# A change to a kernel

A Trainium2 kernel in raw Bass. Each change is traced through the code before it is run; then its result is given, and at the end why.

## The inputs

The reference program's inputs, by name, type and shape:

~~~text
L0_attn_hidden_states: float32 [4, 1024, 128]
L0_attn_Wq: float32 [128, 128]
L0_attn_bq: float32 [128]
L0_attn_Wk: float32 [8, 128]
L0_attn_Wv: float32 [8, 128]
L0_attn_bv: float32 [8]
L0_attn_Wo: float32 [128, 128]
L0_attn_bo: float32 [128]
L0_ffn_w_gate: int32 [384, 128]
L0_ffn_w_up: int32 [384, 128]
L0_ffn_w_down: int32 [128, 384]
L1_attn_Wq: float32 [128, 128]
L1_attn_bq: float32 [128]
L1_attn_Wk: float32 [128, 128]
L1_attn_bk: float32 [128]
L1_attn_Wv: float32 [128, 128]
L1_attn_bv: float32 [128]
L1_attn_Wo: float32 [128, 128]
L1_attn_bo: float32 [128]
L1_attn_beta: float32 [1]
L1_ffn_w_gate: int32 [384, 128]
L1_ffn_w_up: int32 [384, 128]
L1_ffn_w_down: int32 [128, 384]
~~~

## The kernel

This version passes the check below. Parts that the changes do not touch are left out, as marked.

~~~python
import numpy as np
import concourse.bass as bass
from concourse import mybir
from contextlib import ExitStack
F32 = mybir.dt.float32
BF16 = mybir.dt.bfloat16
I32 = mybir.dt.int32
ACT = mybir.ActivationFunctionType
ALU = mybir.AluOpType
AX = mybir.AxisListType
ds = bass.ds
B, T, D = 4, 1024, 128
P = 128
H0, HD = 16, 8
HID = 384
BLK = HID // P
NT = B * T // P
TPC = 4
CH = TPC * P
NC = B * T // CH
# ... lines 21 to 24 left out
HPG = H0 // HG
PAIRS = B * HG
UNITS = 2 * PAIRS
KT = T // P
GROUPS = KT * 2
A_STEPS = TPC * HPG
PROWS = 6 * HD
UP = 64
MROWS = 2
ARENA = 44 * CH
W_Q0, W_KV0, W_O0, W_Q1, W_K1, W_V1, W_O1 = range(7)
W_GATE, W_UP, W_DOWN = (7, 16), (10, 19), (13, 22)
NW = 25
def build(nc, x_in, wf_in, wi_in, vec_in, bo_in, out):
    ctx = ExitStack()
    with ctx:
        def sb(name, shape, dt=F32):
            return ctx.enter_context(nc.sbuf_tensor(name, shape, dt))
        def sem(name):
            return ctx.enter_context(nc.semaphore(name))
        q_near = nc.dram_tensor("q_near", [HD, 2, UNITS, HPG, CH], BF16, kind="Internal").ap()
        q_far = nc.dram_tensor("q_far", [HD, 2, UNITS, HPG, CH], BF16, kind="Internal").ap()
        k_near = nc.dram_tensor("k_near", [PAIRS, HD, 2, 2 * T], BF16, kind="Internal").ap()
        k_far = nc.dram_tensor("k_far", [PAIRS, HD, 2 * T], BF16, kind="Internal").ap()
        c_scr = nc.dram_tensor("c_scr", [PAIRS, 2, P, CH], F32, kind="Internal").ap()
        r_scr = nc.dram_tensor("r_scr", [PAIRS, 2, 4, 2, CH], F32, kind="Internal").ap()
        n_scr = nc.dram_tensor("n_scr", [PAIRS, P // HG, T], F32, kind="Internal").ap()
# ... lines 52 to 56 left out
        xres = sb("xres", [P, NT, D])
        xnT = sb("xnT", [P, B * T])
        wT = sb("wT", [P, NW, D])
# ... lines 60 to 63 left out
        ones_row = sb("ones_row", [MROWS, T], BF16)
        bo_b = sb("bo_b", [P, 2, D])
        cols = sb("cols", [P, 24])
        bq0c, kvbc, bq1c, bk1c, bv1c = (cols[:, n:n + 1] for n in range(5))
        bq1s, bk1s, be = (cols[:, n:n + 1] for n in range(5, 8))
# ... lines 69 to 76 left out
        probs = sb("probs", [P, 2, 4, CH])
        xn = probs[:, :, :, :].rearrange("p a b n -> p (a b n)").rearrange("p (n d) -> p n d", d=D)
        v_st = sb("v_st", [P, 2, KT, 2, 32])
        qa = sb("qa", [P, 2, HPG, CH], BF16)
        ka = sb("ka", [P, 2, T], BF16)
        qb = sb("qb", [P, 2, HPG, CH], BF16)
        kb = sb("kb", [P, 2, T], BF16)
        negmax = sb("negmax", [P, 2, 2, HPG, TPC])
        w_diff = sb("w_diff", [P, 2, D // 2])
        nm_turned = sb("nm_turned", [P, 2, 2, HPG * TPC])
        nm_parts = sb("nm_parts", [P, 2, 2, MROWS, HPG * TPC], BF16)
        ctx_raw = sb("ctx_raw", [P, 2, CH])
# ... lines 89 to 91 left out
        def carve(buffer, at):
            at = [at]
            def part(words):
                at[0] += words
                assert at[0] <= buffer.shape[-1], (at, buffer.shape)
                return buffer[:, at[0] - words:at[0]]
# ... lines 98 to 100 left out
        qf = part(NC * CH).rearrange("p (c t) -> p c t", c=NC)
        nat_words = part(NW * D)
        int_words = part(18 * D)
        w_int = int_words.bitcast(I32).rearrange("p (n d) -> p n d", d=D)
        kvT, k_rest = part(T), part(T)
        k_parts = part(3 * T // 2).bitcast(BF16).rearrange("p (n t) -> p n t", n=3)
        q_rest = part(2 * CH).rearrange("p (s t) -> p s t", s=2)
        q_parts = part(3 * CH).bitcast(BF16).rearrange("p (s n t) -> p s n t", s=2, n=3)
        kvT0 = qf[0:32, 2:4, :].rearrange("p c t -> p (c t)")
        k_parts0 = qf[0:32, 4:7, :].rearrange("p c t -> p (c t)").bitcast(BF16).rearrange("p (n t) -> p n t", n=3)
        k_rest0 = ctx_raw[0:32, :, :].rearrange("p u t -> p (u t)")
        y_sb = part(2 * CH).rearrange("p (s t) -> p s t", s=2)
        hid0 = nat_words[:, 0:2 * BLK * CH].rearrange("p (s n t) -> p s n t", s=2, n=BLK)
        silu0 = int_words[:, 0:2 * CH].rearrange("p (s t) -> p s t", s=2)
        up0 = part(2 * CH).rearrange("p (s t) -> p s t", s=2)
        spare = carve(xnT, 2 * T)
        ctx_in, rec_in = (spare(T)[0:P // HG].rearrange("p (u t) -> p u t", u=2) for _ in range(2))
        part = carve(arena, 0)
        def two(n=1):
            return part(2 * n * CH).rearrange("p (s n t) -> p s n t", s=2, n=n)[:, :, 0 if n == 1 else slice(0, n), :]
        hid1 = two(BLK)
        silu1, up1 = probs[:, 0, :, :], probs[:, 1, :, :]
# ... lines 123 to 130 stand in the diff
        def xnT1(b, n):
            at = b % 2 * T + n * CH
            return xnT[:, at:at + CH]
        ps = ctx.enter_context(nc.psum_tensor("ps", [P, 8, CH], F32))
        ident_ready = sem("ident_ready")
        consts_ready = sem("consts_ready")
        x_loaded = [sem(f"x_loaded{n}") for n in range(NC)]
        wf_loaded = [sem(f"wf_loaded{n}") for n in range(2)]
        wi_loaded = [sem(f"wi_loaded{n}") for n in range(2)]
        vec_loaded = sem("vec_loaded")
        bo_loaded = sem("bo_loaded")
        kb_ones = sem("kb_ones")
# ... lines 143 to 171 left out
        max_taken = sem("max_taken")
# ... lines 173 to 175 left out
        b_scores = sem("b_scores")
        exp_done = sem("exp_done")
        pv_done = sem("pv_done")
        ctx_taken = sem("ctx_taken")
        ctx_stored = [sem(f"ctx_stored{n}") for n in range(2)]
        sums_in = sem("sums_in")
        rsum_ready = sem("rsum_ready")
        rsum_stored = sem("rsum_stored")
        ctx_loaded = sem("ctx_loaded")
        ctx_n_ready = sem("ctx_n_ready")
        ctx_n_stored = sem("ctx_n_stored")
        gu_done = [sem(f"gu_done{n}") for n in range(2)]
        gu_taken = [sem(f"gu_taken{n}") for n in range(2)]
        h_ready = [sem(f"h_ready{n}") for n in range(2)]
# ... lines 190 to 196 stand in the diff
        xn1_ready = sem("xn1_ready")
        x1_turned = sem("x1_turned")
        xnT1_ready = sem("xnT1_ready")
        x1_biased = sem("x1_biased")
        qk1_done = sem("qk1_done")
        v1_done = sem("v1_done")
        sig_ready = sem("sig_ready")
        kv_ready = sem("kv_ready")
        scans = sem("scans")
        ones_ready = sem("ones_ready")
        pair_ready = sem("pair_ready")
        den_step = sem("den_step")
# ... lines 209 to 214 left out
        def wait(eng, s, count):
            if not isinstance(count, int) or count > 0:
                eng.wait_ge(s, count)
# ... lines 218 to 227 left out
        def order_a():
# ... lines 229 to 233 left out
            for n in range(UNITS * GROUPS):
                steps.append([None, None])
                for half in range(2):
                    u, at = divmod(n, GROUPS)
                    if u and (at, half) == (1, 0):
                        lo, hi = slots[a % 2]
                        old = ctx_bank[-1]
                        if abs(old - hi) == 1 and a < ALL_A:
                            ctx_bank.append(lo)
                            slots[a % 2], moved[u] = sorted((old, hi)), a
                        elif abs(old - lo) == 1 and a < ALL_A:
# ... lines 245 to 248 left out
                    elif a < ALL_A:
# ... lines 250 to 252 left out
            assert a == ALL_A and ctx_bank[-1] == LAST_CTX, ctx_bank
# ... lines 254 to 260 left out
            tt, h = divmod(s, HPG // 2)
            return HPG // 2 * part + h, tt
        def parts(b, tc):
            if (b, tc) == (B - 1, 1):
                return slice(0, TPC // 2), slice(TPC // 2, TPC)
            return (slice(0, TPC),)
        def is_first(b):
            return isinstance(b, int) and b == 0
        def y_bank(part):
            return ONES_BANK if part == slice(0, TPC // 2) else Y_BANK
        def is_last(b):
            return isinstance(b, int) and b == B - 1
# ... lines 273 to 285 stand in the diff
            src, parts = nm_turned[:, par, part, :], nm_parts[:, par, part, :, :]
            eng.wait_ge(negmax_turned, j + 1)
            wait(eng, m_in[par][part], 16 * M_LOADS * (u // 2))
            ops.tensor_copy(parts[:, 0, :], src).then_inc(nm_step, 1)
            eng.wait_ge(nm_step, MROWS * j + 1)
            ops.tensor_tensor(parts[:, 1, :], src, parts[:, 0, :], ALU.subtract).then_inc(nm_step, 1)
        def split_q(eng, c, step):
            s = c % 2
            parts = q_parts[:, s, :, :]
            if step == 0:
                eng.wait_ge(q_f32, c + 1)
                for g in range(HG):
                    wait(eng, q_stored[s][g], 64 * (c // 2))
            wait(eng, q_step, 4 * c + step)
            if step in (0, 2):
                dst, src = parts[:, step // 2, :], (qf[:, c, :], q_rest[:, s, :])[step // 2]
                copy = nc.scalar.copy if c >= SPLIT_FROM else nc.vector.tensor_copy
                copy(dst, src).then_inc(q_step, 1)
            else:
                dst, src, part = ((q_rest[:, s, :], qf[:, c, :], parts[:, 0, :]),
                                  (parts[:, 2, :], q_rest[:, s, :], parts[:, 1, :]))[step // 2]
                subtract = nc.gpsimd.tensor_tensor if c >= SPLIT_FROM else nc.vector.tensor_tensor
                subtract(dst, src, part, ALU.subtract).then_inc(q_step, 1)
        def split_k(eng, n, step):
            src, parts, rest = ((kvT0, k_parts0, k_rest0), (kvT, k_parts, k_rest))[n]
# ... lines 311 to 313 left out
            if step in (0, 2):
                copy = (nc.vector.tensor_copy, nc.scalar.copy)[n]
                copy(parts[:, 1 + step // 2, :], (src, rest)[step // 2][:, :]).then_inc(k_split[n], 1)
            else:
                dst, a, b = ((rest[:, :], src[:, :], parts[:, 1, :]),
# ... lines 319 to 321 left out
        def store_q(eng, c, g):
            b, tc = divmod(c, 2)
            rows = slice(HPG * HD * g, HPG * HD * (g + 1))
            eng.wait_ge(q_step, 4 * c + 4)
            u = 2 * (HG * b + g) + tc
            for scr, j, m in ((q_near, 0, 0), (q_near, 1, 1), (q_far, 0, 0), (q_far, 1, 2)):
                dst = scr[:, j, u, :, :].rearrange("d h t -> h d t")
                eng.dma_start(dst, q_parts[rows, tc, m, :]).then_inc(q_stored[tc][g], 16)
        @block.sync
        def _(sp):
            for c in range(NC):
                sp.dma_start(xres[:, c * TPC:(c + 1) * TPC, :],
                             x_in.rearrange("b t d -> (b t) d")[c * CH:(c + 1) * CH, :]
                             .rearrange("(n p) d -> p n d", p=P)).then_inc(x_loaded[c], 16)
            def store_k(b, g, stored):
                rows = k_parts[32 * b:32 * b + HD, :, :] if b else k_parts0[0:HD, :, :]
                near = rows[:, 1:3, :].rearrange("p n t -> p (n t)").unsqueeze(1).broadcast_to([HD, 2, 2 * T])
                sp.dma_start(k_near[HG * b + g, :, :, :], near).then_inc(stored, 16)
                sp.dma_start(k_far[HG * b + g, :, :], rows[:, 0:2, :].rearrange("p n t -> p (n t)")).then_inc(stored, 16)
            def stacks(q_dst, k_dst, low, i, par):
                qn = qn_rd[:, ds(2 * i + par, 1), :].broadcast_to([2 * HD, 2, HPG * CH])
# ... lines 343 to 350 left out
            def load_a(i, par):
                u = 2 * i + par
                moves = stacks(qa, ka, UP, i, par)
                wait(sp, a_scores, A_STEPS * (u - 1))
                for dst, src in moves:
                    sp.dma_start(dst, src).then_inc(a_in[par], 16)
            def load_b(i, par):
                u = 2 * i + par
                moves = stacks(qb, kb, 0, i, par)
                wait(sp, pv_done, GROUPS * (u - 1))
                for dst, src in moves:
                    sp.dma_start(dst, src).then_inc(b_in[par], 16)
# ... lines 363 to 366 left out
            def load_m(i, par, part):
                j = 2 * (2 * i + par) + part
                sp.wait_ge(nm_step, MROWS * (j + 1))
                for p in range(MROWS):
                    for blk in range(MBLK):
                        dst = qb[PROWS + p:PROWS + p + 1, par, :, :].rearrange("p h (n b c) -> p (h n) b c", b=MBLK, c=32)
                        at = 32 * blk
                        sp.dma_start(dst[:, HALF_A * part:HALF_A * (part + 1), blk, :],
                                     nm_parts[at:at + HALF_A, par, part, p, :]).then_inc(m_in[par][part], 16)
# ... lines 376 to 380 left out
            def load_sums(p):
                src = c_scr[ds(p, 1), :, :, :]
                src = bass.AP(tensor=c_scr.tensor, offset=src.offset + 16 * CH,
                              ap=[[32 * CH, 8], [64, 16], [1, 64]])
                address(sp, src)
                for n in range(2):
                    sp.wait_ge(ctx_stored[n], 16 * (p + 1))
                sp.dma_start(sums[:, :], src).then_inc(sums_in, 16)
# ... lines 389 to 393 left out
            def load_ctx(p):
                moves = []
                for par in range(2):
                    for s in range(2):
                        rows = slice(32 * s, 32 * s + 32)
                        moves.append((ctx_in[rows, par, :], c_rd[ds(p, 1), par, :, 8 * s:8 * s + 8, :].squeeze(0)))
                        moves.append((rec_in[rows, par, :], r_scr[ds(p, 1), par, :, s, :].squeeze(0).unsqueeze(1)
                                      .broadcast_to([4, HD, CH])))
                address(sp, *(src for _, src in moves))
                sp.wait_ge(rsum_stored, 16 * (p + 1))
                wait(sp, ctx_n_stored, 16 * p)
                for dst, src in moves:
                    sp.dma_start(dst, src).then_inc(ctx_loaded, 16)
# ... lines 407 to 412 left out
            for par in range(2):
                sp.dma_start(kb[PROWS:PROWS + MROWS, par, :], ones_row[:, :]).then_inc(kb_ones, 16)
# ... lines 415 to 442 left out
                load_m(0, 0, c - 4)
            sp.wait_ge(q_stored[0][1], 64)
            load_a(1, 0)
            for c in range(STORED_FIRST, NC):
                for g in range(HG):
                    store_q(sp, c, g)
            sp.wait_ge(k_stored[1], 32 * (B - 1) * HG)
            for tc in range(2):
                for g in range(HG):
                    sp.wait_ge(q_stored[tc][g], 64 * B)
            def load_cn(b):
                src = n_scr[ds(2 * b, 2)].rearrange("i r t -> (i r) t")
# ... lines 455 to 462 stand in the diff
                if not is_first(i):
                    store_ctx(i - 1, 1)
                    load_b(i, 1)
                    load_v(i, 1)
                    load_m(i, 0, 1)
                    load_sums(i - 1)
                load_m(i, 1, 0)
                if not is_first(i):
                    store_rsum(i - 1)
                    load_ctx(i - 1)
                if not last:
                    load_a(i + 1, 1)
                if last:
                    load_cn(0)
                store_ctx(i, 0)
                if not last:
# ... lines 479 to 483 left out
                if not last:
# ... lines 485 to 488 left out
            def store(b, tc):
                dst = out[ds(b, 1), tc * CH:(tc + 1) * CH, :].squeeze(0).rearrange("(n p) d -> p n d", p=P)
# ... lines 491 to 507 left out
        def add_y0(pool, c):
            pool.wait_ge(y_taken, c + 1)
            pool.wait_ge((xn_ready, xn_late)[c // XN_LATE], TPC * (c % XN_LATE + 1))
            tiles = xres[:, TPC * c:TPC * (c + 1), :]
            nc.gpsimd.tensor_tensor(tiles, tiles, y_sb[:, c % 2, :].rearrange("p (n d) -> p n d", d=D),
                                    ALU.add).then_inc(x_added[0], 1)
        @block.gpsimd
        def _(pool):
# ... lines 516 to 555 left out
            def bias_x(c):
                pool.wait_ge(bo_loaded, 16)
                pool.wait_ge(x_added[0], c + 1)
                tiles = xres[:, TPC * c:TPC * (c + 1), :]
                nc.gpsimd.tensor_tensor(tiles, tiles, bo_b[:, 0, :].unsqueeze(1).broadcast_to([P, TPC, D]),
# ... lines 561 to 593 left out
            def bias_x1(b):
                pool.wait_ge(proj_added, 2 * b + 2)
                for n in range(2):
                    nc.gpsimd.tensor_tensor(xres[:, ds(bt * b + TPC * n, TPC), :], x1[:, TPC * n:TPC * n + TPC, :],
                                            bo_b[:, 1, :].unsqueeze(1).broadcast_to([P, TPC, D]),
# ... lines 599 to 623 left out
        def _(act):
            act.dma_start(wT[:, 0:W_O0, :], wf_in[:, 0:W_O0, :]).then_inc(wf_loaded[0], 16)
# ... lines 626 to 628 left out
            def silu_and_up(layer, n, at, act_g, up):
                slot = n % GU_SLOTS[layer]
                wait(act, h_ready[layer], n + 1 - GU_SLOTS[layer])
                for r in range(2):
                    act.wait_ge(gu_done[layer], 2 * n + r + 1)
                    src = ps[:, gu_bank(layer, 2 * at + r), :]
                    if r == 0:
                        nc.scalar.activation(act_g[:, slot, :], src, ACT.Silu).then_inc(gu_taken[layer], 1)
                    else:
                        nc.scalar.copy(up[:, slot, :], src).then_inc(gu_taken[layer], 1)
            def take_xnT0(c):
                act.wait_ge(x_turned, c + 1)
                nc.scalar.copy(xnT[:, c * CH:(c + 1) * CH], ps[:, 2 + c % 2, :]).then_inc(xnT_ready, 1)
# ... lines 642 to 645 left out
            def take_kv(n):
                for h in range(2):
                    act.wait_ge(kv_proj[n], h + 1)
                    rows, dst = ((slice(0, 32), kvT0), (slice(0, P), kvT))[n]
                    nc.scalar.activation(dst[:, h * CH:(h + 1) * CH], ps[rows, h, :], ACT.Identity,
                                         bias=kvbc[rows, :]).then_inc(kvT_ready[n], 1)
            def take_q(c):
                act.wait_ge(q_proj, c + 1)
                nc.scalar.activation(qf[:, c, :], ps[:, q_bank(c), :], ACT.Identity, bias=bq0c,
                                     scale=Q_SCALE).then_inc(q_f32, 1)
            def take_y0(c):
                act.wait_ge(y_done[0], c + 1)
                wait(act, x_added[0], c - 1)
                nc.scalar.copy(y_sb[:, c % 2, :], ps[:, CTX_BANK, :]).then_inc(y_taken, 1)
# ... lines 660 to 668 left out
            act.dma_start(wT[:, W_O0:7, :], wf_in[:, W_O0:7, :]).then_inc(wf_loaded[1], 16)
# ... lines 670 to 700 left out
            nc.scalar.activation(be, be, ACT.Exp).then_inc(be_exp, 1)
            def normalise1(b):
                act.wait_ge(ln_step, LN_STEPS * (b + 1))
                wait(act, x1_turned, 2 * b)
                for t in range(bt):
                    nc.scalar.activation(xn1[:, t, :], x1[:, t, :], ACT.Identity, bias=nmr[:, t:t + 1],
                                         scale=rstd[:, t:t + 1]).then_inc(xn1_ready, 1)
            def take_xnT1(b):
                for n in range(2):
                    act.wait_ge(x1_turned, 2 * b + n + 1)
                    nc.scalar.copy(xnT1(b, n), ps[:, turn_bank(b, n), :]).then_inc(xnT1_ready, 1)
            def load_table(func):
                nc.scalar.activation(table[:, :], table[:, :], func)
            def take_ctx(i, par):
                u = 2 * i + par
                act.wait_ge(pv_done, GROUPS * (u + 1))
                wait(act, ctx_stored[par], 16 * i)
                nc.scalar.copy(ctx_raw[:, par, :], ps[:, ctx_bank[u], :]).then_inc(ctx_taken, 1)
            def exps(i):
                for g in range(2 * GROUPS):
                    n = 2 * GROUPS * i + g
                    wait(act, pv_done, n - 1)
                    if is_first(i) and g == 1:
                        take_y0(NC - 1)
# ... lines 725 to 735 stand in the diff
            take_ctx(PAIRS - 1, 1)
            def heads(b, tc):
                c = 2 * b + tc
                act.wait_ge(qk1_done, 2 * c + 1)
                wait(act, num_step, 3 * (c - 1))
                src = ps[:, QK_BANKS[2 * tc], :]
                nc.scalar.activation(s_q[:, tc, :], src, ACT.Sigmoid, bias=q_bias, scale=be).then_inc(sig_ready, 1)
                nc.scalar.activation(s_qn[:, tc, :], src, ACT.Sigmoid, bias=nq_bias, scale=nbe).then_inc(sig_ready, 1)
                act.wait_ge(qk1_done, 2 * c + 2)
                wait(act, scans, 3 * (c - 1))
                src = ps[:, QK_BANKS[2 * tc + 1], :]
                nc.scalar.activation(s_k[:, tc, :], src, ACT.Sigmoid, bias=k_bias, scale=be).then_inc(sig_ready, 1)
                nc.scalar.activation(s_kn[:, tc, :], src, ACT.Sigmoid, bias=nk_bias, scale=nbe).then_inc(sig_ready, 1)
            def mix(b):
# ... lines 750 to 756 left out
                for at in range(2 * BLK):
                    silu_and_up(1, 2 * BLK * b + at, at, silu1, up1)
                    if at == BLK - 1 and not is_first(b) and not is_last(b):
# ... lines 760 to 764 left out
        def _(dve):
            nc.vector.memset(table[:, :], 0.0)
            nc.vector.memset(negmax[:, :, :, :, :], 0.0).then_inc(negmax_zero, 1)
            def inverse_root(r, v, t, s, n):
                nc.vector.tensor_scalar(r.bitcast(I32), v.bitcast(I32), -0.5, ROOT_GUESS, ALU.mult, ALU.add
                                        ).then_inc(s, 1)
                for k in range(NEWTON):
                    at = n + 3 * k
                    dve.wait_ge(s, at + 1)
                    nc.vector.tensor_tensor(t, r, r, ALU.mult).then_inc(s, 1)
                    dve.wait_ge(s, at + 2)
                    nc.vector.scalar_tensor_tensor(out=t, in0=t, scalar=-0.5, in1=v, op0=ALU.mult,
                                                   op1=ALU.mult).then_inc(s, 1)
                    dve.wait_ge(s, at + 3)
# ... lines 779 to 793 left out
            def deviations0(n):
                lo, hi = LN_GROUPS[n]
                at = 2 * (hi - lo) + 1
                dve.wait_ge(stats_step[n], at)
                inverse_root(rstd[:, lo:hi], vare[:, lo:hi], tmp32[:, lo:hi], stats_step[n], at)
# ... lines 799 to 802 left out
            def cast_weights(n):
                dve.wait_ge(wi_loaded[n], 16)
                nc.vector.tensor_scalar(wT[:, 7 + 9 * n:16 + 9 * n, :], w_int[:, 9 * n:9 * n + 9, :], W_SCALE, None,
                                        ALU.mult).then_inc(w_cast, 1)
            def subtract_pairs():
                dve.wait_ge(wf_loaded[1], 16)
                for n, s in enumerate((W_Q1, W_K1)):
                    v = wT[:, s, :].rearrange("p (h e) -> p h e", e=2)
# ... lines 811 to 835 left out
            for h in range(2):
                dve.wait_ge(v_turned, h + 1)
                src = ps[:, 5 + h, :].rearrange("p (k b c) -> p b k c", b=B, c=32)[:, :, :, HD:2 * HD]
                for s in range(2):
                    for g in range(HG):
                        nc.vector.tensor_copy(v_all[:, g:PAIRS:HG, 4 * h:4 * h + 4, s, HD * s:HD * s + HD],
                                              src).then_inc(v_all_ready, 1)
            def max_step(a):
# ... lines 844 to 848 left out
                nc.vector.tensor_reduce(negmax[:, par, h // (HPG // 2), h % (HPG // 2), tt:tt + 1], ps[:, lo:hi + 1, :], AX.XY,
                                        ALU.max, negate=True).then_inc(max_taken, 1)
            def turn_max(j):
                u, part = divmod(j, 2)
                par = u % 2
                dve.wait_ge(max_taken, HALF_A * (j + 1))
# ... lines 855 to 871 left out
            def maxima(i):
                for g in range(2 * GROUPS):
                    for a in a_steps(2 * GROUPS * i + g):
# ... lines 875 to 877 left out
                        elif a == ALL_A - 1:
# ... lines 879 to 886 left out
            nc.vector.tensor_tensor(dk_b, bk1c, bk1s, ALU.subtract).then_inc(be_step, 1)
            dve.wait_ge(be_step, 2)
            nc.vector.tensor_tensor(q_bias, dq_b, be, ALU.mult).then_inc(be_step, 1)
            nc.vector.tensor_tensor(k_bias, dk_b, be, ALU.mult).then_inc(be_step, 1)
            nc.vector.tensor_scalar(nbe, be, -1.0, None, ALU.mult).then_inc(be_step, 1)
            dve.wait_ge(be_step, 4)
            nc.vector.tensor_scalar(nq_bias, q_bias, -1.0, None, ALU.mult).then_inc(be_step, 1)
            nc.vector.tensor_scalar(nk_bias, k_bias, -1.0, None, ALU.mult).then_inc(be_step, 1)
            def add_proj(b, n):
                if n == 0:
                    wait(dve, xn1_ready, bt * b)
                    wait(dve, x1_biased, 2 * b)
# ... lines 899 to 905 stand in the diff
                for t in range(TPC * n, TPC * n + TPC):
                    nc.vector.bn_stats(stats1[:, t, :], x1[:, t, :]).then_inc(bn_step, 1)
            def statistics(b):
                dve.wait_ge(bn_step, bt * (b + 1))
                for t in range(bt):
                    nc.vector.bn_aggr(mv1[:, t, :], stats1[:, t, :]).then_inc(ln_step, 1)
                dve.wait_ge(ln_step, LN_STEPS * b + bt)
                nc.vector.tensor_scalar(vare[:, 0:bt], mv1[:, :, 1], EPS, None, ALU.add).then_inc(ln_step, 1)
            def normalise(b):
                dve.wait_ge(ln_step, LN_STEPS * b + bt + 1)
                inverse_root(rstd[:, 0:bt], vare[:, 0:bt], tmp32[:, 0:bt], ln_step, LN_STEPS * b + bt + 1)
                nc.vector.scalar_tensor_tensor(out=nmr[:, 0:bt], in0=mv1[:, :, 0], scalar=-1.0, in1=rstd[:, 0:bt],
                                               op0=ALU.mult, op1=ALU.mult).then_inc(ln_step, 1)
            def first_input(b):
                for t in range(bt):
                    nc.vector.tensor_scalar(xn1[:, t, :], x1[:, t, :], mv1[:, t, 0:1], rstd[:, t:t + 1],
                                            ALU.subtract, ALU.mult).then_inc(xn1_ready, 1)
            def first_copies():
                for n in range(2):
                    dve.wait_ge(x1_turned, n + 1)
                    nc.vector.tensor_copy(xnT1(0, n), ps[:, turn_bank(0, n), :]).then_inc(xnT1_ready, 1)
            def products(b, tc):
# ... lines 928 to 930 left out
                for dst, k in ((kv, s_k), (kvn, s_kn)):
                    nc.vector.scalar_tensor_tensor(out=dst[:, tc, :], in0=ps[:, 2, :], scalar=bv1c,
                                                   in1=k[:, tc, :], op0=ALU.add, op1=ALU.mult
                                                   ).then_inc(kv_ready, 1)
            def running_sums(b, tc):
                c = 2 * b + tc
                dve.wait_ge(kv_ready, 2 * c + 2)
# ... lines 938 to 940 left out
                for n, (dst, k) in enumerate(((c_k, s_k), (c_kv, kv), (c_kvn, kvn))):
                    start = 0.0 if tc == 0 else dst[:, 0, CH - 1:CH]
                    nc.vector.tensor_tensor_scan(dst[:, tc, :], ps[:, ONES_BANK, :], k[:, tc, :], start,
                                                 ALU.mult, ALU.add).then_inc(scans, 1)
            def invert(b, tc):
                c = 2 * b + tc
                dve.wait_ge(den_done, c + 1)
                nc.vector.reciprocal(p4[:, tc, :], ps[:, DEN_BANK, :]).then_inc(rden_ready, 1)
# ... lines 949 to 954 left out
            def add_y1(tc, b):
                wait(dve, out_stored[tc], 16 * b)
                dve.wait_ge(x1_biased, 2 * b + 2)
                for part in parts(b, tc):
                    at = bt * b + TPC * tc
                    dve.wait_ge(y_done[1], 2 * b + tc + 1 + part.start // 2)
                    nc.vector.tensor_tensor(result[:, tc, part, :], xres[:, at + part.start:at + part.stop, :],
                                            ps[:, y_bank(part), :].rearrange("p (n d) -> p n d", d=D)[:, part, :],
                                            ALU.add).then_inc(x_added[1], 1)
            for n in range(2):
                add_proj(0, n)
                tile_sums(0, n)
# ... lines 967 to 977 stand in the diff
            dve.wait_ge(exp_done, 4 * UNITS * GROUPS)
            nc.vector.memset(ps[:, ONES_BANK, :], 1.0).then_inc(ones_ready, 1)
            dve.wait_ge(ones_ready, 1)
            def mix(b):
                if is_last(b):
                    add_y1(0, b - 1)
                products(b, 0)
                running_sums(b, 0)
                if is_first(b):
                    invert_sums(PAIRS - 1)
                else:
                    add_y1(1, b - 1)
# ... lines 990 to 1008 left out
        def _(pe):
            def turn(dst, src):
                return nc.tensor.transpose(dst, src, ident[:, :])
            pe.wait_ge(ident_ready, 2)
            for n in range(WARM_UP):
                nc.tensor.matmul(ps[:, CTX_BANK, 0:P], ident[:, :], ident[:, :], start=True, stop=True)
            def gate_or_up(layer, n, at, rhs):
                k, r = at // 2 % BLK, at % 2
                wait(pe, gu_taken[layer], n + 1 - GU_BANKS[layer])
                nc.tensor.matmul(ps[:, gu_bank(layer, at), :], wT[:, (W_GATE, W_UP)[r][layer] + k, :], rhs,
                                 start=True, stop=True).then_inc(gu_done[layer], 1)
            def gates0(c):
                for n in range(2 * BLK * c, 2 * BLK * (c + 1)):
                    gate_or_up(0, n, n % (4 * BLK), xnT[:, c * CH:(c + 1) * CH])
            def down0(c, t):
# ... lines 1024 to 1026 left out
                for k in range(BLK):
                    last = nc.tensor.matmul(ps[:, CTX_BANK, t * D:(t + 1) * D], hid0[:, c % 2, k, t * P:(t + 1) * P],
                                            wT[:, W_DOWN[0] + k, :], start=(k == 0), stop=(k == BLK - 1))
                if t == TPC - 1:
                    last.then_inc(y_done[0], 1)
            def project_kv(n):
                for h in range(2):
                    for b in range((1, B)[n]):
                        last = nc.tensor.matmul(ps[32 * b:32 * b + 32, h, :], wT[:, W_KV0, 0:32],
                                                xnT[:, b * T + h * CH:b * T + (h + 1) * CH], start=True, stop=True)
                    last.then_inc(kv_proj[n], 1)
            def project_q(c):
                nc.tensor.matmul(ps[:, q_bank(c), :], wT[:, W_Q0, :], xnT[:, c * CH:(c + 1) * CH],
                                 start=True, stop=True).then_inc(q_proj, 1)
            def turn_v():
                pe.wait_ge(kvT_ready[1], 2)
                pe.wait_ge(gu_taken[0], 2 * BLK * SPLIT_FROM)
                for h in range(2):
                    for n in range(4):
                        k = 4 * h + n
                        last = turn(ps[:, 5 + h, n * P:(n + 1) * P], kvT[:, k * P:(k + 1) * P])
                    last.then_inc(v_turned, 1)
            def piece0(m):
                c, r = divmod(m + 2 * BLK, 2 * BLK + TPC)
                c += SPLIT_FROM
                if r < 2 * BLK:
                    n = 2 * BLK * c + r
                    gate_or_up(0, n, n % (4 * BLK), xnT[:, c * CH:(c + 1) * CH])
                else:
                    down0(c - 1, r - 2 * BLK)
            def turn_xn0(c):
                pe.wait_ge((xn_ready, xn_late)[c // XN_LATE], TPC * (c % XN_LATE + 1))
                wait(pe, xnT_ready, c - 1)
                for n in range(TPC):
                    last = turn(ps[:, 2 + c % 2, n * P:(n + 1) * P], xn[:, TPC * c + n, :])
                last.then_inc(x_turned, 1)
            for c in range(EARLY):
                turn_xn0(c)
            pe.wait_ge(wf_loaded[0], 16)
# ... lines 1066 to 1078 left out
            gates0(EARLY)
            for c in range(2 * EARLY, NC):
                turn_xn0(c)
            pe.wait_ge(xnT_ready, NC)
            pe.wait_ge(kvT_ready[0], 2)
            project_kv(1)
            for t in range(TPC):
                down0(1, t)
            turn_v()
            for c in range(EARLY, NC):
                if c in (3, 4):
                    pe.wait_ge(v_all_ready, 4 * (c - 2))
                wait(pe, q_f32, c - 2 if c > 4 else 0)
# ... lines 1092 to 1119 stand in the diff
                h, tt = head_and_tile(s)
                rows = slice(UP, UP + PROWS)
                if half == 0:
                    if s == 0:
                        pe.wait_ge(a_in[par], A_LOADS * (loads + 1))
                    wait(pe, max_taken, a - 1)
                    if a in old_ctx:
                        pe.wait_ge(ctx_taken, old_ctx[a])
                if a < START_A and half == 1:
                    if s == 0:
                        pe.wait_ge(b_in[par], B_LOADS)
                    rows, q, k = slice(0, PROWS), qb, kb
                else:
                    q, k = qa, ka
                mm = nc.tensor.matmul(ps[:, a_banks[a][half], :], q[rows, par, h, tt * P:(tt + 1) * P],
                                      k[rows, par, half * CH:(half + 1) * CH], start=True, stop=True)
                if half == 1:
                    mm.then_inc(a_scores, 1)
            def a_step(a):
                for half in range(2):
                    a_half(a, half)
            def b_score(i, g, k):
                n = 2 * GROUPS * i + g
                par, u_g = divmod(g, GROUPS)
                slot, kt = divmod(u_g, KT)
                rows = slice(0, PROWS + MROWS)
                if u_g == 0 and k == 0:
                    pe.wait_ge(b_in[par], B_LOADS * (i + 1))
                    pe.wait_ge(v_in[par], 16 * (i + 1))
# ... lines 1149 to 1157 stand in the diff
                n = 2 * GROUPS * i + g
                par, u_g = divmod(g, GROUPS)
                slot, kt = divmod(u_g, KT)
                cols = slice(half * CH // 2, (half + 1) * CH // 2)
                pe.wait_ge(exp_done, 4 * n + 4)
                u = 2 * i + par
                if u_g == 0 and u in moved:
                    pe.wait_ge(max_taken, moved[u] - 1)
                elif u_g == 0:
                    wait(pe, ctx_taken, u)
                for q in range(4):
                    last = nc.tensor.matmul(ps[32 * q:32 * q + 32, ctx_bank[u], cols], v_st[:, par, kt, slot, :],
                                            probs[:, g % 2, q, cols], start=(u_g == 0 and half == 0),
                                            stop=(u_g == GROUPS - 1 and half == 1), skip_group_check=True)
                if half == 1:
                    last.then_inc(pv_done, 1)
# ... lines 1174 to 1182 left out
            def main(i):
                for g in range(2 * GROUPS):
                    steps = a_order[2 * GROUPS * i + g]
                    for k in range(2):
                        b_score(i, g, k)
                        if steps[0] is not None:
                            a_half(steps[0], k)
                    before = (i, g - 1) if g > 0 else None if is_first(i) else (i - 1, 2 * GROUPS - 1)
                    if before:
                        if is_first(i) and g == 1:
                            pe.wait_ge(y_taken, NC)
                        pv(*before, 0)
# ... lines 1195 to 1200 stand in the diff
                            a_half(steps[1], k)
                    if before:
                        pv(*before, 1)
# ... lines 1204 to 1216 stand in the diff
            def query(b, tc):
                if tc == 0:
                    pe.wait_ge(xnT1_ready, 2 * b + 2)
                    wait(pe, sig_ready, 8 * b)
                else:
                    wait(pe, gu_taken[1], 4 * BLK * b)
                nc.tensor.matmul(ps[:, QK_BANKS[2 * tc], :], wT[:, W_Q1, :], xnT1(b, tc), start=True, stop=True
                                 ).then_inc(qk1_done, 1)
            def key(b, tc):
                if tc == 0:
                    wait(pe, gu_taken[1], 4 * BLK * b)
                else:
                    pe.wait_ge(sig_ready, 8 * b + 2)
                nc.tensor.matmul(ps[:, QK_BANKS[2 * tc + 1], :], wT[:, W_K1, :], xnT1(b, tc), start=True, stop=True
                                 ).then_inc(qk1_done, 1)
            def value(b, tc):
                wait(pe, kv_ready, 2 * (2 * b + tc))
                nc.tensor.matmul(ps[:, 2, :], wT[:, W_V1, :], xnT1(b, tc), start=True, stop=True).then_inc(v1_done, 1)
            def pair_sums(b, tc):
# ... lines 1236 to 1238 left out
                nc.tensor.matmul(ps[:, DEN_BANK, :], pair[:, :], p3[:, tc, :], start=True, stop=True
                                 ).then_inc(den_done, 1)
            def gates_and_ups(b, tc, blocks=range(2 * BLK)):
                for r in blocks:
                    at = 2 * BLK * tc + r
                    gate_or_up(1, 4 * BLK * b + at, at, xnT1(b, tc))
            def project(b, tc):
# ... lines 1246 to 1249 left out
                for part in parts(b, tc):
                    tiles = range(part.start, part.stop)
                    bank = y_bank(part)
                    if bank == ONES_BANK:
# ... lines 1254 to 1256 left out
                    for n in tiles:
                        for k in range(BLK):
                            nc.tensor.matmul(ps[:, bank, n * D:(n + 1) * D], hid1[:, tc, k, n * P:(n + 1) * P],
                                             wT[:, W_DOWN[1] + k, :], start=(n == part.start and k == 0), stop=False,
                                             skip_group_check=True)
                pe.wait_ge(attn_ready, c + 1)
                for part in parts(b, tc):
                    tiles = range(part.start, part.stop)
                    bank = y_bank(part)
                    for n in tiles:
                        last = nc.tensor.matmul(ps[:, bank, n * D:(n + 1) * D], attn[:, tc, n * P:(n + 1) * P],
                                                wT[:, W_O1, :], start=False, stop=(n == part.stop - 1), skip_group_check=True)
                    last.then_inc(y_done[1], 1)
# ... lines 1270 to 1272 left out
            def mix(b):
# ... lines 1274 to 1278 left out
                if is_first(b):
                    for n in range(2):
                        turn_xn1(1, n)
# ... lines 1282 to 1286 left out
                if is_first(b):
                    pe.wait_ge(xnT1_ready, 4)
                pair_sums(b, 0)
                gates_and_ups(b, 0, range(2, 2 * BLK))
                if not is_first(b) and not is_last(b):
                    for n in range(2):
                        turn_xn1(b + 1, n)
                gates_and_ups(b, 1, range(TPC))
                if b + 2 < B:
                    project_ctx(b + 2, 0)
                pair_sums(b, 1)
                gates_and_ups(b, 1, range(TPC, 2 * BLK))
                if b + 2 < B:
                    project_ctx(b + 2, 1)
                project(b, 0)
            batches(mix)
            project(B - 1, 1)
A_LOADS, B_LOADS = 16 * 4, 16 * 4
MBLK = P // 32
M_LOADS = MROWS * MBLK
HALF_A = A_STEPS // 2
START_A = A_STEPS + 12
ALL_A = UNITS * A_STEPS
CTX_BANK, LAST_CTX = 4, 0
EARLY = 2
SPLIT_FROM = 3
XN_LATE, WARM_UP = 6, 28
# ... lines 1314 to 1320 stand in the diff
GU_BANKS, GU_SLOTS = (3, 2), (2, 4)
DEN_BANK, ONES_BANK, Y_BANK = 1, 7, LAST_CTX
QK_BANKS = (4, 5, 6, 4)
_INS = ['L0_attn_hidden_states', 'weights', 'int_weights', 'vectors', 'output_biases']
def _layout(np, i):
    pairs = [np.ascontiguousarray(i[f"L0_attn_W{n}"]).T for n in "qkv"]
    kv0 = np.concatenate([pairs[1], pairs[2], np.zeros((D, D - 2 * HD), np.float32)], axis=1)
    weights = np.stack([pairs[0], kv0, i['L0_attn_Wo'].T, i['L1_attn_Wq'].T, i['L1_attn_Wk'].T, i['L1_attn_Wv'].T,
                        i['L1_attn_Wo'].T], axis=1)
    ints = []
    for n in range(2):
        ints += [i[f"L{n}_ffn_w_gate"].T, i[f"L{n}_ffn_w_up"].T,
                 i[f"L{n}_ffn_w_down"].T.reshape(BLK, P, D).transpose(1, 0, 2).reshape(P, BLK * D)]
    int_weights = np.concatenate(ints, axis=1).reshape(P, 6 * BLK, D)
# ... lines 1335 to 1344 left out
def kernel(**inputs):
# ... lines 1346 to 1356 left out
    args.append(nc.dram_tensor("out_0_dram", (B, T, D), F32, kind="ExternalOutput").ap())
# ... lines 1358 to 1360 left out
~~~

## The check

Each version is built for the chip and then run in the instruction-level simulator with its race detector on. The run must end, and the outputs must be finite and agree with the reference within bounds. A version can fail by a data race, a semaphore race, a deadlock, NaN or inf, wrong values, a read of memory that it has not written, or a refusal by the build. The simulator fills memory that was never written with NaN and refuses most reads of bytes that still belong to an earlier tile.

## Change 1, to the kernel above

~~~diff
--- before.py
+++ after.py
@@ -123,8 +123,9 @@
         (s_q, s_qn, s_k, s_kn, kv, kvn, c_kv, c_kvn, c_k, c_kn, p1, p2, p3, p4, attn) = (
             two() for _ in range(15))
         result = two().rearrange("p s (n d) -> p s n d", d=D)
-        cn = qa[:].rearrange("p s h t -> p (s h t)").bitcast(F32)[:, 0:T]
-        xn1 = qa[:].rearrange("p s h t -> p (s h t)").bitcast(F32)[:, T:2 * T].rearrange("p (n d) -> p n d", d=D)
+        qa_words = qa[:].rearrange("p s h t -> p (s h t)").bitcast(F32)
+        cn = [qa_words[:, T * n:T * n + T] for n in range(2)]
+        xn1 = qa_words[:, 2 * T:3 * T].rearrange("p (n d) -> p n d", d=D)
         x1 = part(T).rearrange("p (n d) -> p n d", d=D)
         bt = 2 * TPC
         stats1, mv1 = stats[:, 0:bt, :], mv[:, 0:bt, :]
@@ -190,7 +191,7 @@
         y_done = [sem(f"y_done{n}") for n in range(2)]
         y_taken = sem("y_taken")
         x_added = [sem(f"x_added{n}") for n in range(2)]
-        cn_loaded = sem("cn_loaded")
+        cn_loaded = [sem(f"cn_loaded{n}") for n in range(2)]
         proj_done = sem("proj_done")
         proj_added = sem("proj_added")
         ln_step = sem("ln_step")
@@ -273,13 +274,17 @@
         def is_last_pair(i):
             return isinstance(i, int) and i == PAIRS - 1
         def turn_bank(b, n):
-            return 3 if n == 0 else DEN_BANK if b == 1 else 2
+            return ((2, 1), (3, DEN_BANK), (3, 2), (3, 2))[b][n]
+        def proj_bank(b, n):
+            return ((3, 2), (1, 3), (3, 3), (3, 3))[b][n]
+        def in_drain(i, g):
+            return is_last_pair(i) and g >= DRAIN_AT
         def gu_bank(layer, at):
             return 5 + at % GU_BANKS[layer]
         def q_bank(c):
             return 5 + c % 3 if c >= EARLY else (4, 3)[c]
-        def b_bank(g, k):
-            return 5 + (4 * g + k) % 3
+        def b_bank(i, g, k):
+            return DRAIN_BANK + k if in_drain(i, g) else 5 + (4 * g + k) % 3
         def split_max(eng, ops, j):
             u, part = divmod(j, 2)
             par = u % 2
@@ -455,8 +460,8 @@
                 if b == 0:
                     sp.wait_ge(a_scores, A_STEPS * UNITS)
                 sp.wait_ge(ctx_n_stored, 16 * min(2 * b + 2, PAIRS))
-                wait(sp, proj_done, 2 * b)
-                sp.dma_start(cn, src).then_inc(cn_loaded, 16)
+                wait(sp, proj_done, 2 * (b - 1))
+                sp.dma_start(cn[b % 2], src).then_inc(cn_loaded[b % 2], 16)
             def during(i):
                 last = isinstance(i, int) and i + 1 >= PAIRS
                 last2 = isinstance(i, int) and i + 2 >= PAIRS
@@ -725,11 +730,18 @@
                     u, u_g = divmod(n, GROUPS)
                     if u_g == 1 and u in moved:
                         take_ctx(*divmod(u - 1, 2))
+                    if in_drain(i, g):
+                        for k in (0, 2):
+                            bank = b_bank(i, g, k)
+                            act.wait_ge(b_scores, 4 * n + k + 2)
+                            nc.scalar.activation(probs[:, g % 2, k:k + 2, :], ps[:, bank:bank + 2, :],
+                                                 ACT.Exp).then_inc(exp_done, 2)
+                        continue
                     for k in range(4):
                         if u and (u_g, k) == (0, 3) and u not in moved:
                             take_ctx(*divmod(u - 1, 2))
                         act.wait_ge(b_scores, 4 * n + k + 1)
-                        nc.scalar.activation(probs[:, g % 2, k, :], ps[:, b_bank(g, k), :],
+                        nc.scalar.activation(probs[:, g % 2, k, :], ps[:, b_bank(i, g, k), :],
                                              ACT.Exp).then_inc(exp_done, 1)
             pairs(exps)
             load_table(ACT.Sigmoid)
@@ -899,7 +911,7 @@
                 dve.wait_ge(x_biased, 2 * b + n + 1)
                 dve.wait_ge(proj_done, 2 * b + n + 1)
                 nc.vector.tensor_tensor(x1[:, TPC * n:TPC * n + TPC, :], xres[:, ds(bt * b + TPC * n, TPC), :],
-                                        ps[:, 3, :].rearrange("p (n d) -> p n d", d=D),
+                                        ps[:, proj_bank(b, n), :].rearrange("p (n d) -> p n d", d=D),
                                         ALU.add).then_inc(proj_added, 1)
             def tile_sums(b, n):
                 dve.wait_ge(proj_added, 2 * b + n + 1)
@@ -967,11 +979,11 @@
             statistics(0)
             normalise(0)
             first_input(0)
-            first_copies()
             for n in range(2):
                 add_proj(1, n)
                 tile_sums(1, n)
             statistics(1)
+            first_copies()
             normalise(1)
             dve.wait_ge(x1_turned, 2)
             first_input(1)
@@ -1092,28 +1104,43 @@
                 project_q(c)
             pe.wait_ge(q_f32, NC)
             gates0(SPLIT_FROM)
-            def project_ctx(b, n):
-                pe.wait_ge(wf_loaded[1], 16)
-                if n == 0:
-                    pe.wait_ge(cn_loaded, 16 * (b + 1))
-                    pe.wait_ge(max_taken, ALL_A)
-                    wait(pe, xnT1_ready, 2 * b)
-                else:
-                    pe.wait_ge(proj_added, 2 * b + 1)
-                for t in range(TPC):
-                    last = nc.tensor.matmul(ps[:, 3, t * D:(t + 1) * D],
-                                            cn[:, n * CH + t * P:n * CH + (t + 1) * P], wT[:, W_O0, :],
+            def project_ctx(b, n, tiles=range(TPC)):
+                for t in tiles:
+                    if t == 0:
+                        pe.wait_ge(wf_loaded[1], 16)
+                        pe.wait_ge(cn_loaded[b % 2], 16 * (b // 2 + 1))
+                        pe.wait_ge(max_taken, ALL_A)
+                        if (b, n) == (1, 1):
+                            pe.wait_ge(proj_added, 1)
+                        elif b > 1:
+                            pe.wait_ge((xnT1_ready, proj_added)[n], 2 * b + n)
+                    last = nc.tensor.matmul(ps[:, proj_bank(b, n), t * D:(t + 1) * D],
+                                            cn[b % 2][:, n * CH + t * P:n * CH + (t + 1) * P], wT[:, W_O0, :],
                                             start=True, stop=True)
-                last.then_inc(proj_done, 1)
-            def turn_xn1(b, n):
-                pe.wait_ge(xn1_ready, bt * b + TPC * (n + 1))
-                if n == 0:
-                    pe.wait_ge(proj_added, 2 * b + 2)
-                elif b != 1:
-                    wait(pe, kv_ready, 4 * b)
-                for t in range(TPC):
+                    if t == TPC - 1:
+                        last.then_inc(proj_done, 1)
+            def turn_xn1(b, n, tiles=range(TPC)):
+                for t in tiles:
+                    if t == 0:
+                        pe.wait_ge(xn1_ready, bt * b + TPC * (n + 1))
+                        if n == 0:
+                            pe.wait_ge(proj_added, 2 * b + 2)
+                        elif b == 0:
+                            pe.wait_ge(proj_added, 3)
+                        elif b > 1:
+                            pe.wait_ge(kv_ready, 4 * b)
                     last = turn(ps[:, turn_bank(b, n), t * P:(t + 1) * P], xn1[:, n * TPC + t, :])
-                last.then_inc(x1_turned, 1)
+                    if t == TPC - 1:
+                        last.then_inc(x1_turned, 1)
+            def drain_piece(q):
+                for m in (2 * q, 2 * q + 1):
+                    if m < 2 * TPC:
+                        project_ctx(0, m // TPC, [m % TPC])
+                if 0 <= q - TPC < 2 * TPC:
+                    project_ctx(1, (q - TPC) // TPC, [(q - TPC) % TPC])
+                for m in (2 * (q - 3 * TPC), 2 * (q - 3 * TPC) + 1):
+                    if 0 <= m < 2 * TPC:
+                        turn_xn1(0, m // TPC, [m % TPC])
             def a_half(a, half):
                 loads, pos = divmod(a, 2 * A_STEPS)
                 par, s = divmod(pos, A_STEPS)
@@ -1149,9 +1176,15 @@
                 if kt == 0 and k == 0:
                     pe.wait_ge(m_in[par][slot], 16 * M_LOADS * (i + 1))
                 j = 4 * g + k
-                if j != 2:
+                if in_drain(i, g):
+                    used = [m for m in range(4) if b_bank(i, g - 1, m) == b_bank(i, g, k)]
+                    if used:
+                        pe.wait_ge(exp_done, 4 * (n - 1) + used[-1] + 1)
+                    else:
+                        pe.wait_ge(max_taken, ALL_A)
+                elif j != 2:
                     wait(pe, exp_done, 4 * n + k - (1 if j < 2 else 2))
-                nc.tensor.matmul(ps[:, b_bank(g, k), :], kb[rows, par, kt * P:(kt + 1) * P],
+                nc.tensor.matmul(ps[:, b_bank(i, g, k), :], kb[rows, par, kt * P:(kt + 1) * P],
                                  qb[rows, par, 4 * slot + k, :], start=True, stop=True
                                  ).then_inc(b_scores, 1)
             def pv(i, g, half):
@@ -1195,6 +1228,8 @@
                     else:
                         for t in range(2):
                             down0(NC - 1, t)
+                    if in_drain(i, g):
+                        drain_piece(2 * (g - DRAIN_AT))
                     for k in range(2):
                         b_score(i, g, 2 + k)
                         if steps[1] is not None:
@@ -1204,13 +1239,8 @@
                     else:
                         for t in range(2, TPC):
                             down0(NC - 1, t)
-                    for b in range(2):
-                        at = PROJECT_AT[b]
-                        if is_last_pair(i) and g in (at, at + 1):
-                            project_ctx(b, g - at)
-                    if is_last_pair(i) and g == TURN_AT:
-                        for n in range(2):
-                            turn_xn1(0, n)
+                    if in_drain(i, g):
+                        drain_piece(2 * (g - DRAIN_AT) + 1)
             pairs(main)
             for half in range(2):
                 pv(PAIRS - 1, 2 * GROUPS - 1, half)
@@ -1314,7 +1344,7 @@
 STORED_FIRST = 6
 PIECES = (2 * BLK + TPC) * (NC - SPLIT_FROM) - 2 * BLK
 LN_GROUPS = ((0, 2 * TPC), (2 * TPC, NT))
-PROJECT_AT, TURN_AT = (19, 27), 25
+DRAIN_AT, DRAIN_BANK = 18, 4
 ROOT_GUESS, NEWTON = 1597463007.0, 3
 ROOT_STEPS = 1 + 3 * NEWTON
 LN_STEPS = 2 * TPC + 1 + ROOT_STEPS + 1
~~~

### Trace

1. The hunks in order.
   - `cn` becomes two views of `qa`, and `xn1` moves to words 2T:3T.
   - `cn_loaded` becomes two semaphores.
   - `turn_bank` is retabled; `proj_bank` and `in_drain` are new; `b_bank` takes `i` and gives banks 4 to 7 in the drain.
   - `load_cn` waits for `proj_done` one batch later.
   - `exps` runs two-bank activations in the drain.
   - `add_proj` reads `proj_bank`.
   - `first_copies` moves behind `statistics(1)`.
   - `project_ctx` and `turn_xn1` are cut into tiles with new waits; `drain_piece` is new.
   - `b_score` gets drain waits.
   - `main` calls the pieces; the constants change to 18 and 4.

2. Shapes. HG is not printed, but the two-slot code (`HG * b + g`, `n_scr[ds(2 * b, 2)]`) gives HG = 2, so HPG = 8, PAIRS = 8, UNITS = 16, GROUPS = 16. `qa` holds 2·8·512 BF16 per partition, that is 4096 words = 4T. `cn` takes 0:2T and `xn1` takes 2T:3T, disjoint and inside the buffer.

3. Can a DMA into `cn` or a write of `xn1` meet a live read of `qa`? `load_cn(0)` keeps `sp.wait_ge(a_scores, A_STEPS * UNITS)` = 512, the last read of `qa`, and later loads follow on SP. `xn1` is first written by `first_input(0)`, after DVE waits on `proj_done`, incremented by PE matmuls behind all A scores. Closed.

4. Reuse of `cn`. The new wait is `2 * (b - 1)`: b=1 waits for nothing and writes the fresh half; b=2 waits for 2, so both reads of `cn[0]` are over; b=3 waits for 4. PE waits for `16 * (b // 2 + 1)`: 16, 16, 32, 32 on semaphores 0, 1, 0, 1. The second increment of a semaphore starts only after `proj_done` shows that its first wait was passed, so no count can be met by the wrong load.

5. Drain score banks. At g=17, `5 + (68 + k) % 3` gives 7, 5, 6, 7. At g=18, k=0 takes bank 4: `used` is empty, wait `max_taken` 512. k=1, bank 5: used [1], wait 4(n-1)+2. k=2, bank 6: used [2], wait +3. k=3, bank 7: used [0, 3], last gives +4. From g=19, used is [k], wait 4(n-1)+k+1. The drain exps raise the count by 2, so k=0 in effect waits for 2, after which both banks of the pair are free. Closed.

6. Is bank 4 free at g=18 of context as well? The last context bank is asserted to be `LAST_CTX` = 0. Context 14 is copied on ACT at u_g 0 or 1 of unit 15, before exps of g=17, whose `exp_done` PE waits for at k=1; for bank 4 at k=0 the A slots free it through `max_taken`. The choice of banks lies partly in lines 245-252, left out. A move shifts the context bank by two, so from 4 it goes through 2 to reach 0, and bank 4 cannot be unit 14's if it moved into 0.

7. Exps. `act.wait_ge(b_scores, 4 * n + k + 2)` with k=0, 2 covers both banks read. The operand is 1024 words over banks 4-5 or 6-7; the Trainium skill states that one instruction may read several PSUM banks. The `probs` reuse wait `pv_done, n - 1` precedes the branch. `continue` skips `take_ctx` only at u_g ≥ 2, where neither condition holds. Total `exp_done` remains four per group.

8. Can the drain lock up? b_score(g,0) needs exps of g-1, which need scores of g-1 and pv of g-3; all are issued earlier on PE. The first wait for `max_taken` 512 stands before the A steps of g=18, so all 512 must be issued by g=17. START_A = 44 leaves 468 slots, two per group: 234 groups, plus at most 15 skipped slots, ends by n=241 at the latest, that is by g=17. Rows 229-233 are hidden, so this rests on the printed pattern.

9. Drain pieces. q runs 0 to 27. q=0..3 does `project_ctx(0)` two tiles each; q=4..11 does batch 1 one tile each; q=12..15 turns batch 0. Every tile is issued once, in order, with waits at t=0 and increments at t=3. At q=4 (g=20), `cn_loaded[1]` is needed. Its load call is in left-out lines; its printed waits are `ctx_n_stored` 64 and no `proj_done`, so nothing printed ties it to later PE work.

10. Projection banks: (0,0) 3, (0,1) 2, (1,0) 1, all behind `max_taken`. (1,1) returns to 3 behind `proj_added` 1. Batch 2: bank 3 at `xnT1_ready` 4, after turn(1,0) was copied; then `proj_added` 5. Batch 3: 6 and 7. DVE reads the same `proj_bank`. Each overwrite has its reader's count.

11. Turns. (0,0) in bank 2 waits `proj_added` 2, the reader of (0,1). (0,1) in bank 1 waits 3, the reader of (1,0). (1,0) in bank 3 waits 4. (1,1) in bank 1 gets no bank wait: is turn(0,1) copied? It needs `xn1_ready` 16, raised by `first_input(1)`, which DVE's strict FIFO places after `first_copies`; `query(0, 0)` also waits `xnT1_ready` 2. `value(0, 0)` in bank 2 has the same cover. Turn (2,1) in bank 2 waits `kv_ready` 8, four products batches of two.

12. The DVE move. Does turn(0,1)'s need for `proj_added` 3 close a cycle? `add_proj(1, 0)` waits `xn1_ready` 8 (own earlier work), `x1_biased` 2 and `proj_done` 3, issued at q=7. Pool's `bias_x1(0)` waits `proj_added` 2. `add_proj(1, 1)` needs `proj_done` 4 from q=11, before the turns at q=12. Then `first_copies` waits for the turns. Moving it was required by that wait, since in its old place DVE would have stood before `proj_added` 3. `statistics(1)` overwrites `mv1` after `first_input(0)` has finished, by the `xn1_ready` 8 wait. No cycle.

13. The mix phase. `query(0, 0)` writes bank 4, now read by exps until g=31. PE issues the final `pv(PAIRS - 1, 31)` first, which waits for `exp_done` 4n+4, so the last ACT read is over. `memset` of bank 7 waits for all of `exp_done`. The tables are indexed by b; `if b + 2 < B` and the slicing in `xnT1` already need a plain integer.

14. Forecast. No fault was found. The riskiest new access is the score write into bank 4 at g=18, closed by `pe.wait_ge(max_taken, ALL_A)`; next is turn(0,1) in bank 1, closed by `pe.wait_ge(proj_added, 3)`. The remaining doubt is the hidden A order and the place of `load_cn(1)`. The version is expected to pass.

Verdict before the run: it passes the check (chance of passing: 80 in 100).

### Result

The version passed the check. It also gave the right result on a Trainium2 chip.

## Why change 1 passed

A near version failed with a semaphore race:

~~~text
SemaphoreRace: SP (I-794) increments semaphore 187:cn_loaded from 16 to 32 and is not ordered after PE (I-12135)'s wait for it >= 16, which can be met by SP (I-779) (incremented it to 16) and also by this update: on hardware the wait may pass after either.
~~~

From that version to this one:

~~~diff
--- before.py
+++ after.py
@@ -192,5 +192,5 @@
         y_taken = sem("y_taken")
         x_added = [sem(f"x_added{n}") for n in range(2)]
-        cn_loaded = sem("cn_loaded")
+        cn_loaded = [sem(f"cn_loaded{n}") for n in range(2)]
         proj_done = sem("proj_done")
         proj_added = sem("proj_added")
@@ -462,5 +462,5 @@
                 sp.wait_ge(ctx_n_stored, 16 * min(2 * b + 2, PAIRS))
                 wait(sp, proj_done, 2 * (b - 1))
-                sp.dma_start(cn[b % 2], src).then_inc(cn_loaded, 16)
+                sp.dma_start(cn[b % 2], src).then_inc(cn_loaded[b % 2], 16)
             def during(i):
                 last = isinstance(i, int) and i + 1 >= PAIRS
@@ -1109,5 +1109,5 @@
                     if t == 0:
                         pe.wait_ge(wf_loaded[1], 16)
-                        pe.wait_ge(cn_loaded, 16 * (b + 1))
+                        pe.wait_ge(cn_loaded[b % 2], 16 * (b // 2 + 1))
                         pe.wait_ge(max_taken, ALL_A)
                         if (b, n) == (1, 1):
~~~

The near version broke at the early second context load. `cn` now has two halves, and `wait(sp, proj_done, 2 * (b - 1))` asks for 0 at b=1, where the kernel before asked for 2. SP may therefore issue `load_cn(1)` before PE has passed its wait for `load_cn(0)`.

In the near version both loads raised one `cn_loaded`. The message shows SP (I-794) raising it from 16 to 32, unordered after PE (I-12135)'s wait for 16, which I-779 should meet. The diff shows that only `load_cn` raises `cn_loaded`, by 16 a load, so I-779 and I-794 are its first and second loads, b=0 and b=1. The kernel before also had one semaphore, but its wait for `proj_done` 2 put the second load behind PE's matmuls, and so behind PE's first wait.

With `cn_loaded[b % 2]` and `16 * (b // 2 + 1)`, the waits for b=0 to 3 are 16, 16, 32, 32 on semaphores 0, 1, 0, 1. The b=2 increment follows `proj_done` 2 and the b=3 one `proj_done` 4; each shows that the earlier wait on its semaphore was passed.

The message gives the rule: a wait must not be open to a later, unordered increment. The Trainium skill's page on DMA agrees: two DMAs in flight on one semaphore can let a wait pass early, so each slot needs its own.

The trace in hindsight. Step 4 decided it: it gives the waits 16, 16, 32, 32 on alternating semaphores and ties each second increment to `proj_done`, which closes exactly the race that the near version shows. Step 14 ranked bank 4 and bank 1 as riskiest instead; the near version does not differ in the lines it named there, so no run shown singles them out.



Steps 6 and 8 rested on the left-out bank order, step 9 on the left-out call of `load_cn(1)`, and step 2 inferred HG = 2. The pass shows that this order and this call neither locked nor raced in the simulator. The right result on the chip is a separate run.

To carry over. When a buffer is doubled and the wait before its refill is relaxed by one round, check whether the two loads still share a completion semaphore: the later load's increment must be ordered after the earlier load's wait or after the increments that this wait counts, or go to a semaphore of its own.
